# A change to a kernel

A Trainium2 kernel in Tile. Each change is traced through the code before it is run; then its result is given, and at the end why.

## The inputs

From the reference program:

~~~python
kernel_name = 'mk_conv_attn_hybrid_d2_conv_nhwc128_65abf6'
~~~

The reference program's inputs, by name, type and shape:

~~~text
x: float32 [16, 56, 56, 128]
L0_conv_w_qkv: float32 [128, 384]
L0_conv_pos_emb: float32 [13, 13]
L0_conv_w_out: float32 [128, 128]
L0_conv_b_out: float32 [128]
L1_attn_W: float32 [384, 128]
L1_attn_b: float32 [384]
L1_ffn_W: float32 [128, 128]
L1_ffn_V: float32 [128, 128]
L1_ffn_gamma: float32 [128]
L1_ffn_beta: float32 [128]
~~~

## The kernel

This version passes the check below. Parts that the changes do not touch are left out, as marked.

~~~python
import heapq
from contextlib import ExitStack
import concourse.bass as bass
import concourse.tile as tile
from concourse import mybir
from concourse.masks import make_identity
from concourse._compat import with_exitstack
F32 = mybir.dt.float32
AF = mybir.ActivationFunctionType
ALU = mybir.AluOpType
AX = mybir.AxisListType
WS = 7
DISP = 3
NEG = -1e30
HEADS, HD = 4, 32
ROW_PIECES = ((0, 3, 48), (48, 51, 5), (53, 0, 3))
U_ORDER = (7, 0, 1, 2, 3, 4, 5, 6)
KB = 8
WARM = 16
TOL2 = 2.0 ** -38
class Buf:
    def __init__(self, tag):
        self.tag = tag
        self.users = 0
class Step:
    def __init__(self, engine, cost, rank, emit, after, takes, drops, lag):
        self.engine, self.cost, self.rank, self.emit = engine, cost, rank, emit
        self.takes, self.drops, self.lag = takes, drops, lag
        self.then = []
        self.missing = 0
        for a in after:
            if a is not None:
                a.then.append(self)
                self.missing += 1
class Plan:
    HOP = 0.3
    def __init__(self, bufs):
        self.left = dict(bufs)
        self.steps = []
    def step(self, engine, cost, rank, emit, after=(), takes=(), drops=(), lag=None):
        s = Step(engine, cost, rank, emit, after, takes, drops, lag)
        for d in drops:
            d.users += 1
        self.steps.append(s)
        return s
    def emit(self):
        ready = {}
        events = []
        n = 0
        busy = {}
        done = 0
        def push(t, kind, s):
            nonlocal n
            n += 1
            heapq.heappush(events, (t, n, kind, s))
        for s in self.steps:
            ready.setdefault(s.engine, [])
            busy.setdefault(s.engine, False)
            if not s.missing:
                push(0.0, "ready", s)
        order = []
        while events:
            t = events[0][0]
            while events and events[0][0] <= t:
                _, _, kind, s = heapq.heappop(events)
                if kind == "ready":
                    ready[s.engine].append(s)
                elif kind == "idle":
                    busy[s.engine] = False
                else:
                    for d in s.drops:
                        d.users -= 1
                        if not d.users:
                            self.left[d.tag] += 1
                    for a in s.then:
                        a.missing -= 1
                        if not a.missing:
                            ready[a.engine].append(a)
            for e, steps in ready.items():
                if busy[e]:
                    continue
                best = None
                for s in steps:
                    if (best is None or s.rank < best.rank) and all(
                        self.left[d.tag] > 0 for d in s.takes
                    ):
                        best = s
                if best is None:
                    continue
                steps.remove(best)
                for d in best.takes:
                    self.left[d.tag] -= 1
                busy[e] = True
                order.append(best)
                best.start = t
                done += 1
                push(t + best.cost, "idle", best)
                lag = best.cost if best.lag is None else best.lag
                push(t + lag + self.HOP, "done", best)
        assert done == len(self.steps), (done, len(self.steps))
        self.span = t
        for s in order:
            s.emit()
@with_exitstack
def tile_conv_attn_hybrid(
    ctx: ExitStack,
    tc: tile.TileContext,
    x: bass.AP,
    w_qkv: bass.AP,
    pos_bias: bass.AP,
    w_out: bass.AP,
    b_out: bass.AP,
    attn_wT: bass.AP,
# ... lines 114 to 123 left out
):
    nc = tc.nc
    B, H, W, C = x.shape
    P = 128
    T = H * W
    CH = 2 * W
    NCH = T // CH
    G = 4
    NG = NCH // G
    NW = W // WS
    WT = WS * WS
    UT = NW * WT
    NU = H // WS
    const = ctx.enter_context(tc.tile_pool(name="const", bufs=1))
    dram = ctx.enter_context(
        tc.tile_pool(name="dram", bufs=1, space=bass.MemoryType.DRAM)
    )
    x3_d = dram.tile([B, T, C], F32, name="x3_d")
    xs_d = dram.tile([CH // KB, P, B, KB, NCH], F32, name="xs_d")
    ident = const.tile([P, P], F32, name="ident")
    make_identity(nc, ident)
    wqkv_sb = const.tile([P, 3 * P], F32, name="wqkv_sb")
    nc.sync.dma_start(wqkv_sb, w_qkv)
    gavg_sb = const.tile([P, P], F32, name="gavg_sb")
    nc.scalar.dma_start(gavg_sb, group_avg)
    wout_sb = const.tile([P, P], F32, name="wout_sb")
    nc.scalar.dma_start(wout_sb, w_out)
    bout_sb = const.tile([CH, C], F32, name="bout_sb")
    nc.scalar.dma_start(bout_sb, b_out.partition_broadcast(CH))
    awT_sb = const.tile([P, 3 * P], F32, name="awT_sb")
    nc.scalar.dma_start(awT_sb, attn_wT)
    bv_sb = const.tile([CH, C], F32, name="bv_sb")
    nc.scalar.dma_start(bv_sb, attn_b[2 * C : 3 * C].partition_broadcast(CH))
    fw_sb = const.tile([P, P], F32, name="fw_sb")
    nc.scalar.dma_start(fw_sb, ffn_w)
    fwT_sb = const.tile([P, P], F32, name="fwT_sb")
    nc.scalar.dma_start(fwT_sb, ffn_wT)
    fvT_sb = const.tile([P, P], F32, name="fvT_sb")
    nc.scalar.dma_start(fvT_sb, ffn_vT)
    gamma_sb = const.tile([P, 1], F32, name="gamma_sb")
    nc.scalar.dma_start(gamma_sb, gamma.unsqueeze(1))
    beta_sb = const.tile([P, 1], F32, name="beta_sb")
    nc.scalar.dma_start(beta_sb, beta.unsqueeze(1))
    causal_sb = const.tile([CH, CH], F32, name="causal_sb")
    nc.scalar.dma_start(causal_sb, causal)
    mhalf = const.tile([P, 1], F32, name="mhalf")
    nc.gpsimd.memset(mhalf, -0.5)
    bqk_sb = const.tile([P, 2], F32, name="bqk_sb")
    nc.scalar.dma_start(bqk_sb, attn_b[0 : 2 * C].rearrange("(i p) -> p i", p=P))
    bqk_neg = const.tile([P, 2], F32, name="bqk_neg")
    nc.vector.tensor_scalar(bqk_neg, bqk_sb, -1.0, None, ALU.mult)
    bqk_one = const.tile([P, 2], F32, name="bqk_one")
    nc.vector.tensor_scalar(bqk_one, bqk_sb, 1.0, None, ALU.add)
    mean_sb = const.tile([P, P], F32, name="mean_sb")
    nc.gpsimd.memset(mean_sb, 1.0 / C)
    fwc_sb = const.tile([P, P], F32, name="fwc_sb")
    fmean = const.tile([P, 1], F32, name="fmean")
# ... lines 181 to 185 left out
    awc_sb = const.tile([P, 3 * P], F32, name="awc_sb")
    fwTc_sb = const.tile([P, P], F32, name="fwTc_sb")
    with tc.tile_pool(name="ps_c", bufs=2, space=bass.MemoryType.PSUM) as ps_c:
        for w, to, n in ((awT_sb, awc_sb, 3 * P), (fwT_sb, fwTc_sb, P)):
            pc = ps_c.tile([P, n], F32, tag="c", name=f"pcm_{n}")
            nc.tensor.matmul(pc, mean_sb, w, start=True, stop=True)
            nc.vector.tensor_tensor(to, w, pc, ALU.subtract)
            nc.vector.tensor_scalar(to, to, float(C) ** 0.5, None, ALU.mult)
    wmask_sb = const.tile([P, 2, NW, WT], F32, name="wmask_sb")
    nc.sync.dma_start(wmask_sb, win_mask)
    pb_sb = const.tile([P, WT], F32, name="pb_sb")
    nc.gpsimd.memset(pb_sb, 0.0)
    nc.sync.dma_start(pb_sb[0:WT, :], pos_bias)
    nc.sync.dma_start(pb_sb[64 : 64 + WT, :], pos_bias)
    nc.vector.tensor_tensor(
        wmask_sb.rearrange("p a w k -> p (a w) k"),
        wmask_sb.rearrange("p a w k -> p (a w) k"),
        pb_sb.unsqueeze(1).to_broadcast([P, 2 * NW, WT]),
        ALU.add,
    )
    bst = const.tile([P, B * NG, 6], F32, name="bst")
    with ExitStack() as s1:
        keep = s1.enter_context(tc.tile_pool(name="keep", bufs=1))
        big = s1.enter_context(tc.tile_pool(name="big", bufs=1))
        work = s1.enter_context(tc.tile_pool(name="work", bufs=2))
        small = s1.enter_context(tc.tile_pool(name="small", bufs=4))
        psum = bass.MemoryType.PSUM
        ps_a = s1.enter_context(tc.tile_pool(name="ps_a", bufs=2, space=psum))
        ps_b = s1.enter_context(tc.tile_pool(name="ps_b", bufs=3, space=psum))
        ps_st = s1.enter_context(tc.tile_pool(name="ps_st", bufs=1, space=psum))
        BK = 512
        p_bufs = []
        for i in range(2):
            pb = keep.tile([P, 2, NW, 64], F32, name=f"p_buf{i}")
            nc.gpsimd.memset(pb, 0.0)
            p_bufs.append(pb)
        q_bufs = []
        for i in range(2):
            qb = keep.tile([P, UT + 64 - WT + 1], F32, name=f"q_buf{i}")
            nc.gpsimd.memset(qb, 0.0)
            q_bufs.append(qb)
        v_bufs = []
        for i in range(2):
            vb = keep.tile([CH, G, C + 1], F32, name=f"v_buf{i}")
            nc.gpsimd.memset(vb, 1.0)
            v_bufs.append(vb)
        xw_bufs = []
        for i in range(2):
            xb = keep.tile([P, NU, NW, 64], F32, name=f"xw_buf{i}")
            nc.gpsimd.memset(xb, 0.0)
            xw_bufs.append(xb)
        plan = Plan(
            {
                "a": 2,
                "b": 3,
                "xt": 3,
                "oT": 2,
                "xsT": 1,
                "kT": 2,
                "v": 2,
                "s": 2,
                "pT": 2,
                "xn": 2,
                "xnT": 2,
# ... lines 250 to 256 left out
        SLOT = 13.0
        def load(b, rank, after):
# ... lines 259 to 261 left out
            def emit():
                t["xt"] = big.tile([CH, NCH, C], F32, tag="xt", name=f"xt_{b}", bufs=3)
                for r in range(2):
                    for j, col, n in ROW_PIECES:
                        nc.sync.dma_start(
                            t["xt"][W * r + j : W * r + j + n], src[r, col : col + n]
                        )
            s = plan.step("SP", 1.0, rank, emit, after, takes=[buf], lag=10.0)
            return t, buf, s
        def transpose_group(pt, xg):
            for cc in range(G):
                nc.tensor.transpose(pt[:, cc, :], xg[:, cc, :], ident[:CH, :CH])
        def turned(b, t, loaded, free_xw, rank):
            xw = xw_bufs[b % 2]
            o = {"xw": xw}
            turns, copies = [], []
            R = 2 * G
            stats = []
            o["st"] = None
            for g in range(NG):
                bt = Buf("b")
                rk = rank + SLOT * 6.0 * g / NG
                def turn(g=g):
                    o[g] = ps_b.tile([P, G, CH], F32, tag="b", name=f"ptx_{b}_{g}")
                    transpose_group(o[g], t["xt"][:, G * g : G * (g + 1), :])
                def copy(g=g):
                    rows = o[g].rearrange("p c (r w j) -> p (c r) w j", r=2, w=NW)
                    y = R * g
                    while y < R * (g + 1):
                        u, i = divmod((y - DISP) % H, WS)
                        n = min(WS - i, R * (g + 1) - y)
                        dst = xw[:, u, :, 0:WT].rearrange("p w (i j) -> p i w j", i=WS)
                        nc.scalar.copy(
                            dst[:, i : i + n], rows[:, y - R * g : y - R * g + n]
                        )
                        y += n
                def stat(g=g):
                    if o["st"] is None:
                        o["st"] = small.tile(
                            [P, NG, 6], F32, tag="gst", name=f"gst_{b}", bufs=2
                        )
                    nc.vector.bn_stats(
                        o["st"][:, g, :], o[g].rearrange("p c t -> p (c t)")
                    )
                pe = plan.step("PE", 0.4, rk, turn, [loaded, *free_xw], takes=[bt])
                cp = plan.step("ACT", 0.75, rk, copy, [pe], drops=[bt])
                stats.append(plan.step("DVE", 0.63, rk, stat, [pe], drops=[bt]))
                turns.append(pe)
                copies.append(cp)
            rk = rank + SLOT * 6.0
            bg, bv, bb = Buf("b"), Buf("b"), Buf("b")
            def mean():
                o["mv"] = small.tile([P, 2], F32, tag="mv", name=f"mv_{b}", bufs=2)
                nc.vector.bn_aggr(o["mv"], o["st"].rearrange("p g s -> p (g s)"))
            def group_mean():
                o["pg"] = ps_b.tile([P, 1], F32, tag="b", name=f"pgm_{b}")
                nc.tensor.matmul(o["pg"], gavg_sb, o["mv"][:, 0:1], start=True, stop=True)
            def spread():
                o["gm"] = small.tile([P, 1], F32, tag="gm", name=f"gm_{b}", bufs=2)
                nc.vector.tensor_copy(o["gm"], o["pg"])
                d = small.tile([P, 1], F32, tag="gd", name=f"gd_{b}", bufs=2)
                nc.vector.tensor_scalar(d, o["pg"], o["mv"][:, 0:1], None, ALU.subtract)
                o["q"] = small.tile([P, 1], F32, tag="gq", name=f"gq_{b}", bufs=2)
                nc.vector.tensor_scalar(
                    o["q"], d, d, o["mv"][:, 1:2], ALU.mult, ALU.add
                )
            def group_var():
                o["pv"] = ps_b.tile([P, 1], F32, tag="b", name=f"pgv_{b}")
                nc.tensor.matmul(o["pv"], gavg_sb, o["q"], start=True, stop=True)
            def eps():
                o["ve"] = small.tile([P, 1], F32, tag="gve", name=f"gve_{b}", bufs=2)
                nc.vector.tensor_scalar(o["ve"], o["pv"], 1e-5, None, ALU.add)
            def root():
                o["rs"] = small.tile([P, 1], F32, tag="grs", name=f"grs_{b}", bufs=2)
                nc.gpsimd.tensor_tensor(o["rs"], o["ve"], mhalf, ALU.pow)
            def weights():
                o["ws"] = work.tile([P, 3 * P], F32, tag="ws", name=f"ws_{b}")
                nc.scalar.activation(o["ws"], wqkv_sb, AF.Copy, scale=o["rs"])
            def shift():
                o["pb"] = ps_b.tile([P, 3], F32, tag="b", name=f"pgb_{b}")
                for i in range(3):
                    nc.tensor.matmul(
                        o["pb"][:, i : i + 1],
                        o["ws"][:, i * P : (i + 1) * P],
                        o["gm"],
                        start=True,
                        stop=True,
                    )
            def biases():
                bias = small.tile([P, 3], F32, tag="gbias", name=f"gbias_{b}", bufs=2)
                o["bias"] = bias
                nc.vector.tensor_scalar(
                    bias[:, 0:1], o["pb"][:, 0:1], -(HD**-0.5), None, ALU.mult
                )
                nc.vector.tensor_scalar(
                    bias[:, 1:3], o["pb"][:, 1:3], -1.0, None, ALU.mult
                )
            s = plan.step("DVE", 0.4, rk, mean, stats)
            s = plan.step("PE", 0.1, rk, group_mean, [s], takes=[bg])
            s = plan.step("DVE", 0.7, rk, spread, [s], drops=[bg])
            s = plan.step("PE", 0.1, rk, group_var, [s], takes=[bv])
            s = plan.step("DVE", 0.2, rk, eps, [s], drops=[bv])
            s = plan.step("POOL", 0.6, rk, root, [s])
            ws = plan.step("ACT", 0.62, rk, weights, [s])
            s = plan.step("PE", 0.4, rk, shift, [ws], takes=[bb])
            s = plan.step("DVE", 0.35, rk, biases, [s], drops=[bb])
            return o, turns, [*copies, ws, s]
        def row_parts(u):
            y0 = WS * u + DISP
            if y0 + WS <= H:
                return ((0, y0, WS),)
            return ((0, y0, H - y0), (H - y0, 0, WS - (H - y0)))
        last_turn = [None, None]
        last_score = [None, None]
        def window_row(b, u, i, o, t, normed, oT_buf, rank):
            n = f"{b}_{u}"
            d = {}
            xr = o["xw"][:, u]
            xk = xr[:, :, 0:WT]
            bq, bk, bv = Buf("b"), Buf("b"), Buf("b")
            kT, v, s, pT = Buf("kT"), Buf("v"), Buf("s"), Buf("pT")
            asc, apt, apa = Buf("a"), Buf("a"), Buf("a")
            qT = q_bufs[i % 2]
            pr = p_bufs[i % 2]
            nb = 2 * NW
            def proj(j, key):
                d[key] = ps_b.tile([P, NW, WT], F32, tag="b", name=f"{key}_{n}")
                nc.tensor.matmul(
                    d[key], o["ws"][:, j * P : (j + 1) * P], xk, start=True, stop=True
                )
            def q_out():
                nc.scalar.activation(
                    qT[:, 0:UT],
                    d["pq"].rearrange("p w k -> p (w k)"),
                    AF.Identity,
                    bias=o["bias"][:, 0:1],
                    scale=HD**-0.5,
                )
            def k_out():
                d["kT"] = work.tile([P, UT], F32, tag="kT", name=f"kT_{n}")
                nc.scalar.activation(
                    d["kT"],
                    d["pk"].rearrange("p w k -> p (w k)"),
                    AF.Identity,
                    bias=o["bias"][:, 1:2],
                )
            def values():
                d["pv"] = ps_b.tile([P, NW // 2, P], F32, tag="b", name=f"pv_{n}")
                for w2 in range(NW // 2):
                    nc.tensor.matmul(
                        d["pv"][:, w2, :],
                        xr[:, 2 * w2 : 2 * w2 + 2, :].rearrange("p w k -> p (w k)"),
                        o["ws"][:, 2 * P : 3 * P],
                        start=True,
                        stop=True,
                    )
            def v_out():
                d["v"] = work.tile([P, NW // 2, P], F32, tag="v", name=f"v_{n}")
                nc.scalar.copy(d["v"], d["pv"])
            def scores():
                sc = ps_a.tile([P, 2, BK], F32, tag="a", name=f"sc_{n}")
                d["sc"] = sc
                for hh in range(2):
                    for w in range(NW):
                        for hp in range(2):
                            r = HD * (2 * hp + hh)
                            nc.tensor.matmul(
                                sc[64 * hh : 64 * hh + 64, hp, w * WT : (w + 1) * WT],
                                qT[r : r + HD, w * WT : w * WT + 64],
                                d["kT"][r : r + HD, w * WT : (w + 1) * WT],
                                start=True,
                                stop=True,
                            )
            def masked():
                d["s"] = work.tile([P, 2, NW, WT], F32, tag="s", name=f"s_{n}")
                mask = wmask_sb[:, 1 if u == NU - 1 else 0]
                nc.vector.tensor_tensor(
                    d["s"].rearrange("p h w k -> p h (w k)"),
                    d["sc"][:, :, 0:UT],
                    mask.rearrange("p w k -> p (w k)")
                    .unsqueeze(1)
                    .to_broadcast([P, 2, UT]),
                    ALU.add,
                )
                d["sf"] = d["s"].rearrange("p h w k -> p (h w) k")
            def maxima():
                d["mx"] = small.tile([P, nb], F32, tag="mx", name=f"mx_{n}")
                nc.vector.tensor_reduce(d["mx"], d["sf"], AX.X, ALU.max)
            def minus():
                nc.gpsimd.tensor_tensor(
                    d["sf"],
                    d["sf"],
                    d["mx"].unsqueeze(2).to_broadcast([P, nb, WT]),
                    ALU.subtract,
                )
            prf = pr.rearrange("p h w k -> p (h w) k")[:, :, 0:WT]
            def expo():
                nc.scalar.activation(prf, d["sf"], AF.Exp)
            def sums():
                d["sm"] = small.tile([P, nb], F32, tag="sm", name=f"sm_{n}")
                nc.vector.tensor_reduce(d["sm"], prf, AX.X, ALU.add)
                d["rc"] = small.tile([P, nb], F32, tag="rc", name=f"rc_{n}")
                nc.vector.reciprocal(d["rc"], d["sm"])
            def scaled():
                nc.gpsimd.tensor_tensor(
                    prf, prf, d["rc"].unsqueeze(2).to_broadcast([P, nb, WT]), ALU.mult
                )
            def turn():
                pt = ps_a.tile([P, 2, NW // 2, P], F32, tag="a", name=f"ptp_{n}")
                d["pt"] = pt
                for hp in range(2):
                    for w2 in range(NW // 2):
                        nc.tensor.transpose(
                            pt[:, hp, w2, :],
                            pr[:, hp, 2 * w2 : 2 * w2 + 2, :].rearrange(
                                "p w k -> p (w k)"
                            ),
                            ident,
                        )
            def turn_out():
                d["pT"] = work.tile([P, 2, NW // 2, P], F32, tag="pT", name=f"pT_{n}")
                nc.scalar.copy(d["pT"], d["pt"])
            def mix():
                pa = ps_a.tile([P, 2, BK], F32, tag="a", name=f"pa_{n}")
                d["pa"] = pa
                for w2 in range(NW // 2):
                    for h in range(HEADS):
                        for par in range(2):
                            a = 64 * par
                            nc.tensor.matmul(
                                pa[HD * h : HD * (h + 1), par, w2 * WT : (w2 + 1) * WT],
                                d["v"][a : a + WT, w2, HD * h : HD * (h + 1)],
                                d["pT"][
                                    a : a + WT, h // 2, w2, 64 * (h % 2) : 64 * (h % 2) + WT
                                ],
                                start=True,
                                stop=True,
                            )
            def mix_out():
                if "oT" not in t:
                    t["oT"] = big.tile([P, H, W], F32, tag="oT", name=f"oT_{b}", bufs=2)
                rows = t["oT"].rearrange("p y (w q j) -> p q w y j", w=NW // 2, q=2)
                for par in range(2):
                    src = d["pa"][:, par, 0 : UT // 2].rearrange(
                        "p (w i j) -> p w i j", w=NW // 2, i=WS
                    )
                    for i0, y0, m in row_parts(u):
                        nc.scalar.activation(
                            rows[:, par, :, y0 : y0 + m],
                            src[:, :, i0 : i0 + m],
                            AF.Identity,
                            bias=o["bias"][:, 2:3],
                        )
            st = plan.step
            pq = st("PE", 0.7, rank, lambda: proj(0, "pq"), [*normed, last_score[i % 2]], takes=[bq])
            q = st("ACT", 0.6, rank, q_out, [pq], drops=[bq])
            pk = st("PE", 0.67, rank, lambda: proj(1, "pk"), [pq], takes=[bk])
            k = st("ACT", 0.59, rank, k_out, [pk], takes=[kT], drops=[bk])
            pv = st("PE", 0.87, rank, values, [pk], takes=[bv])
            vo = st("ACT", 0.59, rank, v_out, [pv], takes=[v], drops=[bv])
            sc = st("PE", 1.8, rank, scores, [q, k, last_turn[i % 2]], takes=[asc], drops=[kT])
            last_score[i % 2] = sc
            m = st("DVE", 0.98, rank, masked, [sc], takes=[s], drops=[asc])
            m = st("DVE", 0.96, rank, maxima, [m])
            m = st("POOL", 1.5, rank, minus, [m])
            e = st("ACT", 0.88, rank, expo, [m], drops=[s])
            m = st("DVE", 1.22, rank, sums, [e])
            m = st("POOL", 1.52, rank, scaled, [m])
            tu = st("PE", 0.87, rank, turn, [m], takes=[apt])
            last_turn[i % 2] = tu
            tu = st("ACT", 1.01, rank, turn_out, [tu], takes=[pT], drops=[apt])
            mi = st("PE", 0.75, rank, mix, [tu, vo], takes=[apa], drops=[pT, v])
            takes = [oT_buf] if u == U_ORDER[0] else []
            return pv, st("ACT", 0.85, rank, mix_out, [mi], takes=takes, drops=[apa])
        last_pd = [None, None]
        chain = {"state": None, "kept": None}
        def layer_scale(t, g, d, key, rank, after):
            n = f"{key}{t['b']}_{g}"
            def stats():
                st6 = small.tile([CH, G, 6], F32, tag="lst", name=f"lst_{n}")
                d["st"] = st6
                for cc in range(G):
                    nc.vector.bn_stats(st6[:, cc, :], t["xt"][:, G * g + cc, :])
            def join():
                s6 = d["st"].rearrange("p c s -> p s c")
                dm = small.tile([CH, G], F32, tag="ld", name=f"ld_{n}")
                v = small.tile([CH, G], F32, tag="lv", name=f"lv_{n}")
                nc.gpsimd.tensor_tensor(dm, s6[:, 1], s6[:, 4], ALU.subtract)
                nc.gpsimd.tensor_tensor(v, s6[:, 2], s6[:, 5], ALU.add)
                nc.gpsimd.tensor_tensor(dm, dm, dm, ALU.mult)
                nc.gpsimd.tensor_scalar(dm, dm, C / 4.0, C * 1e-5, ALU.mult, ALU.add)
                nc.gpsimd.tensor_tensor(v, v, dm, ALU.add)
                d["rs"] = small.tile([CH, G], F32, tag="lrs", name=f"lrs_{n}")
                nc.gpsimd.tensor_tensor(
                    d["rs"], v, mhalf[:CH].to_broadcast([CH, G]), ALU.pow
                )
            def scale():
                d["xn"] = work.tile([CH, G, C], F32, tag="xn", name=f"xn_{n}")
                nc.gpsimd.tensor_tensor(
                    d["xn"],
                    t["xt"][:, G * g : G * (g + 1), :],
                    d["rs"].unsqueeze(2).to_broadcast([CH, G, C]),
                    ALU.mult,
                )
            def turn():
                d["pt"] = ps_b.tile([P, G, CH], F32, tag="b", name=f"pt_{n}")
                transpose_group(d["pt"], d["xn"])
            xn, bt = Buf("xn"), Buf("b")
            s = plan.step("DVE", 1.14, rank, stats, after)
            s = plan.step("POOL", 2.2, rank, join, [s])
            sc = plan.step("POOL", 1.04, rank, scale, [s], takes=[xn])
            s = plan.step("PE", 0.4, rank, turn, [sc], takes=[bt], drops=[xn])
            return s, bt, sc
        def token_group(b, g, i, t, turned_x, rows_done, oT_buf, rank):
            n = f"{b}_{g}"
# ... lines 577 to 580 left out
            def plus_bias():
                nc.gpsimd.tensor_tensor(
                    t["xt"][:, sl, :],
                    t["xt"][:, sl, :],
                    bout_sb.unsqueeze(1).to_broadcast([CH, G, C]),
                    ALU.add,
                )
            def project():
                d["po"] = ps_b.tile([CH, G, C], F32, tag="b", name=f"po_{n}")
                oTf = t["oT"].rearrange("p y w -> p (y w)")
                for cc in range(G):
                    c = G * g + cc
                    nc.tensor.matmul(
                        d["po"][:, cc, :],
                        oTf[:, c * CH : (c + 1) * CH],
                        wout_sb,
                        start=True,
                        stop=True,
                    )
            def plus_attention():
                nc.vector.tensor_tensor(
                    t["xt"][:, sl, :], d["po"], t["xt"][:, sl, :], ALU.add
                )
            bo = Buf("b")
            s0 = st("POOL", 1.28, rank - SLOT, plus_bias, [turned_x])
            s1 = st(
                "PE",
                0.9,
                rank,
# ... lines 610 to 613 left out
            )
            s = st("DVE", 0.7, rank, plus_attention, [s0, s1], drops=[bo])
            s, bt, scaled = layer_scale(t, g, d, "a", rank, [s])
            def x_out():
                d["xnT"] = work.tile([P, G, CH], F32, tag="xnT", name=f"xnT_{n}")
                nc.scalar.copy(d["xnT"], d["pt"])
            xnT = Buf("xnT")
            xo = st("ACT", 0.55, rank, x_out, [s], takes=[xnT], drops=[bt])
            def feature(j):
                key = f"f{j}"
                bp, r, f = Buf("b"), Buf("r"), Buf(key)
                def proj():
                    d[f"p{j}"] = ps_b.tile([P, G * CH], F32, tag="b", name=f"pqk{j}_{n}")
                    nc.tensor.matmul(
                        d[f"p{j}"],
                        awc_sb[:, j * P : (j + 1) * P],
                        d["xnT"].rearrange("p c t -> p (c t)"),
                        start=True,
                        stop=True,
                    )
                def relu():
                    d[f"r{j}"] = work.tile([P, G * CH], F32, tag="r", name=f"r{j}_{n}")
                    nc.scalar.activation(
                        d[f"r{j}"],
                        d[f"p{j}"],
                        AF.Relu,
                        bias=bqk_neg[:, j : j + 1],
                        scale=-1.0,
                    )
                def expo():
                    nc.scalar.activation(d[f"r{j}"], d[f"r{j}"], AF.Exp, scale=-1.0)
                def larger():
                    d[key] = work.tile([P, G, CH], F32, tag=key, name=f"{key}_{n}")
                    nc.vector.scalar_tensor_tensor(
                        d[key].rearrange("p c t -> p (c t)"),
                        d[f"p{j}"],
                        bqk_one[:, j : j + 1],
                        d[f"r{j}"],
                        ALU.add,
                        ALU.max,
                    )
                p = st("PE", 0.78, rank, proj, [xo], takes=[bp], drops=[xnT])
                s = st("ACT", 0.64, rank, relu, [p], takes=[r])
                s = st("ACT", 0.59, rank, expo, [s])
# ... lines 658 to 660 left out
            def values():
                d["pv"] = ps_b.tile([CH, G, C], F32, tag="b", name=f"plv_{n}")
                for cc in range(G):
                    nc.tensor.matmul(
                        d["pv"][:, cc, :],
                        d["xnT"][:, cc, :],
                        awc_sb[:, 2 * P : 3 * P],
                        start=True,
                        stop=True,
                    )
            def v_out():
                nc.vector.tensor_tensor(
                    v1[:, :, 0:C],
                    d["pv"],
                    bv_sb.unsqueeze(1).to_broadcast([CH, G, C]),
                    ALU.add,
                )
            bv = Buf("b")
            s = st("PE", 0.87, rank, values, [xo, last_pd[i % 2]], takes=[bv], drops=[xnT])
            vo = st("DVE", 0.66, rank, v_out, [s], drops=[bv])
            def turn_k():
                d["pk"] = ps_b.tile([CH, G, C], F32, tag="b", name=f"ptk_{n}")
                for cc in range(G):
                    nc.tensor.transpose(d["pk"][:, cc, :], d["f1"][:, cc, :], ident)
            def k_out():
                d["k"] = work.tile([CH, G, C], F32, tag="k", name=f"k_{n}")
                nc.scalar.copy(d["k"], d["pk"])
            bk, k, bA, A = Buf("b"), Buf("k"), Buf("b"), Buf("A")
            s = st("PE", 0.44, rank, turn_k, [fk], takes=[bk], drops=[bfk])
            ko = st("ACT", 0.59, rank, k_out, [s], takes=[k], drops=[bk])
            def products():
                d["pA"] = ps_b.tile([CH, G, CH], F32, tag="b", name=f"pA_{n}")
                for cc in range(G):
                    nc.tensor.matmul(
                        d["pA"][:, cc, :],
                        d["f1"][:, cc, :],
                        d["f0"][:, cc, :],
                        start=True,
                        stop=True,
                    )
            def A_out():
                d["A"] = work.tile([CH, G, CH], F32, tag="A", name=f"A_{n}")
                nc.vector.tensor_tensor(
                    d["A"],
                    d["pA"],
                    causal_sb.unsqueeze(1).to_broadcast([CH, G, CH]),
                    ALU.mult,
                )
            s = st("PE", 0.82, rank, products, [fq, fk], takes=[bA], drops=[bfk])
            Ao = st("DVE", 0.63, rank, A_out, [s], takes=[A], drops=[bA])
            apn = Buf("a")
            def attend(cc):
                c = G * g + cc
                if cc == 0:
                    d["pn"] = ps_a.tile([CH, 2, BK], F32, tag="a", name=f"pn_{n}")
                to = d["pn"][:, cc // 2, (C + 1) * (cc % 2) : (C + 1) * (cc % 2 + 1)]
                if c > 0:
                    nc.tensor.matmul(
                        to, d["f0"][:, cc, :], t["state"], start=True, stop=False
                    )
                nc.tensor.matmul(
                    to, d["A"][:, cc, :], v1[:, cc, :], start=c == 0, stop=True
                )
            def gather(cc):
                c = G * g + cc
                if c == 0:
                    t["pd"] = ps_st.tile([P, C + 1], F32, tag="st", name=f"pd_{b}")
                nc.tensor.matmul(
                    t["pd"],
                    d["k"][:, cc, :],
                    v1[:, cc, :],
                    start=c == 0,
                    stop=True,
                    skip_group_check=True,
                )
            def copy_state(cc):
                t["state"] = work.tile(
                    [P, C + 1], F32, tag="state", name=f"state_{b}_{G * g + cc}", bufs=2
                )
                nc.scalar.copy(t["state"], t["pd"])
            pns = []
            s = None
            for cc in range(G):
                takes = [apn] if cc == 0 else []
                drops = [bfq, A]
                pn = st(
                    "PE",
                    0.45,
                    rank,
# ... lines 750 to 753 left out
                )
                s = pn
                pns.append(pn)
                if G * g + cc == NCH - 1:
                    chain["state"] = None
                    continue
                gt = st(
                    "PE",
                    0.22,
                    rank,
                    lambda cc=cc: gather(cc),
                    [ko, vo, chain["kept"], pn],
                    drops=[k],
                )
# ... lines 768 to 772 left out
            def divisors():
                pn4 = d["pn"][:, :, 0 : 2 * (C + 1)].rearrange(
                    "p a (i c) -> p a i c", i=2
                )
                d["pn4"] = pn4
                den = small.tile([CH, 2, 2], F32, tag="den", name=f"den_{n}")
                nc.vector.tensor_scalar(den, pn4[:, :, :, C], 1e-6, None, ALU.add)
                d["rd"] = small.tile([CH, 2, 2], F32, tag="rd", name=f"rd_{n}")
                nc.vector.reciprocal(d["rd"], den)
            def update():
                for cc in range(G):
                    c = G * g + cc
                    nc.vector.scalar_tensor_tensor(
                        t["xt"][:, c, :],
                        d["pn4"][:, cc // 2, cc % 2, 0:C],
                        d["rd"][:, cc // 2, cc % 2 : cc % 2 + 1],
                        t["xt"][:, c, :],
                        ALU.mult,
                        ALU.add,
                    )
            s = st("DVE", 0.36, rank, divisors, pns)
            up = st("DVE", 1.4, rank, update, [s, scaled], drops=[apn])
            s, bt, scaled = layer_scale(t, g, df, "f", rank, [up])
            def xs_out():
                if "xsT" not in t:
                    t["xsT"] = big.tile([P, CH, NCH], F32, tag="xsT", name=f"xsT_{b}")
                nc.scalar.copy(
                    t["xsT"][:, :, sl], df["pt"].rearrange("p c j -> p j c")
                )
            def whole():
                d["pw"] = ps_b.tile([P, G * CH], F32, tag="b", name=f"pw_{n}")
                nc.tensor.matmul(
                    d["pw"], fwTc_sb, t["xsT"][:, :, sl], start=True, stop=True
                )
            def batch_stats():
                nc.vector.bn_stats(bst[:, b * NG + g, :], d["pw"])
            bw = Buf("b")
            takes = [t["xs_buf"]] if g == 0 else []
            xs = st("ACT", 0.55, rank, xs_out, [s], takes=takes, drops=[bt])
            s = st("PE", 0.78, rank, whole, [xs], takes=[bw], drops=[t["xs_buf"]])
            st("DVE", 0.63, rank, batch_stats, [s], drops=[bw])
            return up, xs, scaled
        def store(b, t, xt_buf, done, rank):
            dst = x3_d[b].rearrange("(c r w) ch -> r w c ch", r=2, w=W)
            def emit():
                for r in range(2):
                    for j, col, n in ROW_PIECES:
                        nc.sync.dma_start(
                            dst[r, col : col + n], t["xt"][W * r + j : W * r + j + n]
                        )
            plan.step("SP", 1.0, rank, emit, done, drops=[xt_buf], lag=10.0)
# ... lines 824 to 840 left out
        for b in range(B):
# ... lines 842 to 851 left out
            for s, u in enumerate(U_ORDER):
                pv, rows[u] = window_row(
                    b, u, b * NU + s, o, t, normed, oT_buf, base + SLOT * s
                )
                readers.append(pv)
            free_xw[b % 2] = readers
            ups, xss, scs = [], [], []
            for g in range(NG):
                need = {(y - DISP) % H // WS for y in range(2 * G * g, 2 * G * (g + 1))}
                up, xs, sc = token_group(
                    b,
                    g,
# ... lines 864 to 869 left out
                )
                ups.append(up)
                xss.append(xs)
                scs.append(sc)
            end = base + SLOT * (NU + 4)
            store(b, t, xt_buf, [*ups, *scs], end)
# ... lines 876 to 878 left out
        bmv = const.tile([P, 2], F32, name="bmv")
        nc.vector.bn_aggr(bmv, bst.rearrange("p g s -> p (g s)"))
        bsc = const.tile([P, 1], F32, name="bsc")
        nc.vector.tensor_scalar(bsc, bmv[:, 1:2], 1e-5, None, ALU.add)
        nc.gpsimd.tensor_tensor(bsc, bsc, mhalf, ALU.pow)
        nc.vector.tensor_tensor(bsc, bsc, gamma_sb, ALU.mult)
        bsh = const.tile([P, 1], F32, name="bsh")
        nc.vector.tensor_tensor(bsh, bmv[:, 0:1], bsc, ALU.mult)
        nc.vector.tensor_tensor(bsh, beta_sb, bsh, ALU.subtract)
        fws = const.tile([P, P], F32, name="fws")
        nc.vector.tensor_scalar(fws, fwc_sb, bsc, None, ALU.mult)
        ptw = ps_b.tile([P, P], F32, tag="b", name="ptw")
        nc.tensor.transpose(ptw, fws, ident)
        fwsT = const.tile([P, P], F32, name="fwsT")
        nc.vector.tensor_copy(fwsT, ptw)
    SEG = NCH
    NJ = CH // KB
    GB = B // 2
    NCOL = GB * SEG
    Q4 = 4 * SEG
    NQ = B // 4
# ... lines 900 to 907 left out
    with ExitStack() as s2:
        rin = s2.enter_context(tc.tile_pool(name="rin", bufs=3))
        ryo = s2.enter_context(tc.tile_pool(name="ryo", bufs=2))
        rst = s2.enter_context(tc.tile_pool(name="rst", bufs=1))
        psum = bass.MemoryType.PSUM
        ps_s = s2.enter_context(tc.tile_pool(name="ps_s", bufs=6, space=psum))
        ps_o = s2.enter_context(tc.tile_pool(name="ps_o", bufs=2, space=psum))
        y0 = rst.tile([P, B, SEG], F32, name="y0")
        yend = rst.tile([P, B, SEG], F32, name="yend")
        nc.gpsimd.memset(y0, 0.0)
        def load_block(m, n):
            xs = rin.tile([P, B, KB, SEG], F32, tag="xs", name=f"xs_{n}_{m}")
            nc.sync.dma_start(xs, xs_d[m])
            return xs
        def inputs(xs, g, k, ns, n):
            bank = ps_s.tile([P, 2, GB, ns], F32, tag="s", name=f"sd_{n}_{g}")
# ... lines 924 to 934 left out
        def step(z, y_prev, y):
            with tc.high_priority():
                if y_prev is not None:
                    nc.tensor.matmul(
                        z, fvT_sb, y_prev, start=False, stop=True, skip_group_check=True
                    )
                nc.scalar.activation(y, z, AF.Sigmoid, bias=bsh)
        def warm_up():
# ... lines 943 to 945 left out
            for j in range(first, CH, 2):
# ... lines 947 to 950 left out
                for i in range(2):
                    for g in range(2):
                        if j + i == CH - 1:
                            y = y0[:, GB * g : GB * (g + 1), 1:SEG]
                        else:
                            yw = ryo.tile(
# ... lines 957 to 961 left out
        def segments(n):
            prev = [y0[:, GB * g : GB * (g + 1), :] for g in range(2)]
            for m in range(NJ):
                xs = load_block(m, n)
                x3 = rin.tile([Q4, NQ, KB, C], F32, tag="x3", name=f"x3_{n}_{m}")
                nc.sync.dma_start(x3, x3_q[:, :, KB * m : KB * (m + 1), :])
                y = ryo.tile([P, KB, B, SEG], F32, tag="y", name=f"y_{n}_{m}")
                o = ryo.tile([Q4, NQ, KB, C], F32, tag="o", name=f"o_{n}_{m}")
                for k in range(0, KB, 2):
                    banks = [inputs(xs, g, k, SEG, f"{n}{m}_{k}") for g in range(2)]
                    for i in range(2):
# ... lines 973 to 976 left out
                        po = ps_o.tile([Q4, NQ, C], F32, tag="o", name=f"pot_{n}{m}_{k + i}")
                        for q in range(NQ):
                            nc.tensor.transpose(
# ... lines 980 to 982 left out
                                ),
                                ident,
                            )
                        nc.vector.tensor_tensor(
# ... lines 987 to 993 left out
        d = rst.tile([P, B, SEG - 1], F32, name="seam")
# ... lines 995 to 999 left out
        cnt = rst.tile([P, 1], F32, name="seam_count")
        nc.vector.tensor_reduce(cnt, d, AX.XY, ALU.add)
        ones = rst.tile([P, 1], F32, name="ones")
        nc.vector.memset(ones, 1.0)
        pc = ps_o.tile([1, 1], F32, tag="o", name="pc")
        nc.tensor.matmul(pc, cnt, ones, start=True, stop=True)
        bad = rst.tile([1, 1], mybir.dt.int32, name="bad")
# ... lines 1007 to 1034 left out
def _arrays(inputs):
    import numpy as np
    a = {k: np.asarray(v) for k, v in inputs.items()}
    idx = np.array([[i, j] for i in range(WS) for j in range(WS)])
    rel = idx[None, :, :] - idx[:, None, :] + WS - 1
# ... lines 1040 to 1053 left out
    arrays.update(_constants())
    return {f"in_{k}_dram": np.ascontiguousarray(v) for k, v in arrays.items()}
def _program(arrays):
    import concourse.bacc as bacc
    nc = bacc.Bacc("TRN2", target_bir_lowering=False, num_devices=1)
    args = [
        nc.dram_tensor(n, a.shape, mybir.dt.from_np(a.dtype), kind="ExternalInput").ap()
        for n, a in arrays.items()
    ]
    shape = arrays["in_x_dram"].shape
    args.append(nc.dram_tensor("out_0_dram", shape, F32, kind="ExternalOutput").ap())
    with tile.TileContext(nc) as tc:
        tile_conv_attn_hybrid(tc, *args)
    return nc
def kernel(**inputs):
    from concourse.bass_utils import run_bass_kernel_spmd as run
    arrays = _arrays(inputs)
    r = run(_program(arrays), [arrays], core_ids=[0])
    return r.results[0]["out_0_dram"]
~~~

## The check

Each version is built for the chip and then run in the instruction-level simulator with its race detector on. The run must end, and the outputs must be finite and agree with the reference within bounds. A version can fail by a data race, a semaphore race, a deadlock, NaN or inf, wrong values, a read of memory that it has not written, or a refusal by the build. The simulator fills memory that was never written with NaN and refuses most reads of bytes that still belong to an earlier tile. Tile gives a tile its slot at its first write; tiles of one tag take their slots in the order in which the code first writes them, while other ready work may be reordered; a deadlock over slots is found when the kernel is built.

## Change 1, to the kernel above

~~~diff
--- before.py
+++ after.py
@@ -214,6 +214,9 @@
         ps_b = s1.enter_context(tc.tile_pool(name="ps_b", bufs=3, space=psum))
         ps_st = s1.enter_context(tc.tile_pool(name="ps_st", bufs=1, space=psum))
         BK = 512
+        NQ2 = 64 + WT
+        for i in range(2):
+            nc.vector.memset(ps_a.tile([P, 2, BK], F32, tag="a", name=f"clear_{i}"), 0.0)
         p_bufs = []
         for i in range(2):
             pb = keep.tile([P, 2, NW, 64], F32, name=f"p_buf{i}")
@@ -221,8 +224,7 @@
             p_bufs.append(pb)
         q_bufs = []
         for i in range(2):
-            qb = keep.tile([P, UT + 64 - WT + 1], F32, name=f"q_buf{i}")
-            nc.gpsimd.memset(qb, 0.0)
+            qb = keep.tile([P, UT], F32, name=f"q_buf{i}")
             q_bufs.append(qb)
         v_bufs = []
         for i in range(2):
@@ -391,7 +393,7 @@
                 )
             def q_out():
                 nc.scalar.activation(
-                    qT[:, 0:UT],
+                    qT,
                     d["pq"].rearrange("p w k -> p (w k)"),
                     AF.Identity,
                     bias=o["bias"][:, 0:1],
@@ -426,8 +428,8 @@
                         for hp in range(2):
                             r = HD * (2 * hp + hh)
                             nc.tensor.matmul(
-                                sc[64 * hh : 64 * hh + 64, hp, w * WT : (w + 1) * WT],
-                                qT[r : r + HD, w * WT : w * WT + 64],
+                                sc[64 * hh : 64 * hh + WT, hp, w * WT : (w + 1) * WT],
+                                qT[r : r + HD, w * WT : (w + 1) * WT],
                                 d["kT"][r : r + HD, w * WT : (w + 1) * WT],
                                 start=True,
                                 stop=True,
@@ -472,15 +474,15 @@
                 for hp in range(2):
                     for w2 in range(NW // 2):
                         nc.tensor.transpose(
-                            pt[:, hp, w2, :],
-                            pr[:, hp, 2 * w2 : 2 * w2 + 2, :].rearrange(
+                            pt[:, hp, w2, 0:NQ2],
+                            pr[0:NQ2, hp, 2 * w2 : 2 * w2 + 2, :].rearrange(
                                 "p w k -> p (w k)"
                             ),
-                            ident,
+                            ident[0:NQ2, 0:NQ2],
                         )
             def turn_out():
                 d["pT"] = work.tile([P, 2, NW // 2, P], F32, tag="pT", name=f"pT_{n}")
-                nc.scalar.copy(d["pT"], d["pt"])
+                nc.scalar.copy(d["pT"][..., 0:NQ2], d["pt"][..., 0:NQ2])
             def mix():
                 pa = ps_a.tile([P, 2, BK], F32, tag="a", name=f"pa_{n}")
                 d["pa"] = pa
~~~

### Trace

1. The hunks, in order.
- H1: adds `NQ2 = 64 + WT` = 113, and two VectorE memsets of fresh `ps_a` tiles `clear_0`, `clear_1`, tag "a", shape [128, 2, 512] fp32, 2 banks each.
- H2: `q_buf{i}` shrinks from [P, UT+16] to [P, UT]; its GpSimd memset goes.
- H3: `q_out` writes the whole `qT` in place of `qT[:, 0:UT]`.
- H4: the `scores` matmuls write partitions `64*hh : 64*hh + WT` of `sc` (tag "a") and take 49 columns of `qT` in place of 64.
- H5: the `turn` transposes read `pr[0:113]`, write `pt[:, hp, w2, 0:113]` (tag "a"), and use `ident[0:113, 0:113]`.
- H6: `turn_out` copies only columns 0:113 of `pt` into `pT` (tag "pT").

2. Sizes. `ROW_PIECES` covers 48+5+3 = 56 columns, so W = 56. `U_ORDER` has 8 entries, so NU = 8 and H = 56. NW = 8, WT = 49, UT = 392, CH = 112, NCH = 28, NG = 7. PSUM: `ps_a` 2 slots × 2 banks, `ps_b` 3 × 1, `ps_st` 1, for 8 banks in all. The clear tiles have the size of `sc`, so the total does not grow.

3. H1, legality and slots. A VectorE fp32 write into PSUM is a 4-byte write, which the Trainium skill's page "PSUM — Partial Sum Buffer" lists as allowed for that engine. `clear_0` takes one slot of tag "a" at its memset and `clear_1` takes the other. Neither has a reader, so each is released after its memset. Can the `Plan` count `"a": 2` deadlock against them? The memsets wait on nothing, and they are written before any plan step is emitted, so both slots come free before the first `sc` needs one. Their VectorE neighbours are the `wmask_sb` add and the first `bn_stats`, which touch other memory. The zeros belong to `clear_0` and `clear_1`, not to any later tile of the tag.

4. H2 and H3, who writes `qT`. `q_out` writes all 128 partitions × 392 columns from `pq` [P, 8, 49] flattened to 392, so the shapes agree. In `scores`, w = 0 reads columns 0:49, w = 4 reads 196:245, and w = 7 reads 343:392, which ends at UT. The old read for w = 7 ran to 407 and needed the padding and the memset. The new one stays inside what `q_out` wrote, and `sc = st("PE", ..., scores, [q, k, ...])` emits it after `q`. The removed memset carried only its own write-before-write edge to `q_out`. This hunk is closed.

5. H4, what `scores` writes. The stationary operand is `qT[r:r+32, 49 columns]`, so M = 49, and the moving operand is [32, 49]. With hh = 0, the output is partitions 0:49, with r = 0 into bank hp = 0 and r = 64 into bank hp = 1. With hh = 1, the output is partitions 64:113, with r = 32 and r = 96. Output starts are 0 and 64, as before. Row tiles 0 and 32 share bank 0 but write quadrants 0-1 and 2-3, and 49 partitions still span two quadrants each, so no two row tiles meet in one bank × quadrant. Each matmul has `start=True`, so nothing accumulates. Written under `sc_{n}`: partitions 0-48 and 64-112, columns 0:392 of both banks. Partitions 49-63 and 113-127 are not written by any instruction under that name. Before the change, M = 64 covered 0-63 and 64-127, which is all 128.

6. The first reader of `sc` is `masked`, unchanged:
`d["sc"][:, :, 0:UT]` into `d["s"]` [P, 2, NW, WT].
This read spans all 128 partitions. Does anything fill partitions 49-63 and 113-127 of `sc` first? The same PSUM page states that bytes a `first_mm` matmul does not write keep their old data, with only the bits cleared, and that inactive partitions of a written quadrant are left untouched. So the matmuls do not fill them.

7. The trips. The first window row (b = 0, u = 7, `sc_0_7`) is the first plan tile of tag "a", since `pt`, `pa` and `pn` all depend on an earlier `sc`. It takes a slot last written by `clear_0` or `clear_1`. The read covers 30 partitions × 2 banks × 392 columns whose bytes were written under the clear tile. They hold 0.0, but they still belong to an earlier tile, and the simulator refuses such a read. In a middle trip and the last trip (u = 6), the slot was last used by a `ptp`, `pa` or `pn` tile. `pn` writes 112 partitions × 258 columns and `pa` writes 128 × 196, so the stale bytes are then foreign data as well. The fault is met on the first `masked`, whichever slot is given, on every schedule.

8. H5. The input is `pr[0:113, hp, 2 windows × 64]` = [113, 128], the output is [128, 113], and the identity is [113, 113]. This has the same form as `transpose_group` with `ident[:CH, :CH]`: the identity size equals the input's partition count. The output is fp32, at offset `w2*128` within bank hp, and ends at most at column 3×128+113 = 497 < 512. `pr` is memset whole, and `expo` and `scaled` write `prf` on all 128 partitions. Rows 49-63 of `pr` come from the stale score rows. After the transpose they sit in columns 49-63 of `pt`, and each such column depends only on its own row if the transpose moves data without arithmetic. The Trainium skill does not say how a NaN there would spread in the simulator. That question lies downstream of step 7.

9. H6. `turn_out` reads `pt[..., 0:113]`, exactly the columns H5 writes, on all 128 partitions. `mix` reads `pT[a : a + WT, h // 2, w2, 64*(h%2) : 64*(h%2) + WT]`, which is columns 0:49 or 64:113, inside the copied range. Columns 113-127 of `pT` are never read. The passing code does not show `...` indexing on a tile, and the printed lines do not settle whether the builder takes it. The Trainium skill does not say, so no verdict rests on it.

10. Left-out lines (the rest of the plan's pool table, `load`, `store_inputs`, the tail of `turned`) are not touched by the diff and do not decide any step above. Within the printed `window_row`, no step stands between `scores` and `masked`: `m = st("DVE", 0.98, rank, masked, [sc], ...)`.

11. Weighing. Space, slot order and operand shapes close in steps 2-5, 8 and 9. The certain fault is the read in `masked` of partitions 49-63 and 113-127 of `sc_0_7`, which the narrowed matmuls no longer write and which the clear memsets wrote under other tiles. It comes ahead of any NaN or value effect in later trips. A refusal by the build over the new indexing form is possible but not shown by any line. The forecast is that the build succeeds and the simulator stops at the first `masked` on a read of bytes that still belong to an earlier tile.

Verdict before the run: it reads memory that it has not written, or goes out of bounds (chance of passing: 7 in 100).

### Result

The version read memory that it had not written, or went out of bounds.

~~~text
RuntimeError: Attempt to read data for psum tensor sc_0_7_379 (id: 29) accessed memory that's potentially conflicting with
  - clear_0_149 (line 219, id: 3)
~~~

## Trying a fix

Steps 6 and 7 found this fault. `sc_0_7_379` is the first `scores` tile, read by `masked`; `clear_0_149` is the tile that line 219 zeroed. A repair must write partitions 49-63 and 113-127 under each `sc` name, so the clear moves into `scores`.

~~~diff
--- before.py
+++ after.py
@@ -216,6 +216,4 @@
         BK = 512
         NQ2 = 64 + WT
-        for i in range(2):
-            nc.vector.memset(ps_a.tile([P, 2, BK], F32, tag="a", name=f"clear_{i}"), 0.0)
         p_bufs = []
         for i in range(2):
@@ -424,4 +422,5 @@
                 sc = ps_a.tile([P, 2, BK], F32, tag="a", name=f"sc_{n}")
                 d["sc"] = sc
+                nc.vector.memset(sc[:, :, 0:UT], 0.0)
                 for hh in range(2):
                     for w in range(NW):
~~~

The memset covers all that `masked` reads, and the narrowed matmuls overwrite their 49 rows with `start=True`, leaving zeros in the gaps. Those rows stay finite if `win_mask` is finite there, and `mix` uses none of their columns. The slot count is unchanged. The new risk is a VectorE first write to tag "a", which waits for a slot; its earlier users are emitted before it, so a deadlock is unlikely. Chance of passing: 87 in 100.

The patched version passed the check.

The run confirms that the memset in `scores` gives `masked` written bytes under each `sc` name; the patched version was not run on a chip. The patch cures the fault and keeps the narrowing. It gives up the one-time clear: every window row now has a VectorE memset before its matmuls, which the `Plan` costs do not count. "A repair must write" is false: the chain from `masked` could instead read only written partitions.

## Why change 1 failed

The deciding rule is the checker's: most reads of bytes that still belong to an earlier tile are refused, and the VectorE read in `masked` is one of them. The kernel before the change wrote `64 * hh : 64 * hh + 64`, which covered every partition under the name of `sc` itself.

Likely only the checker objects (not run on a chip). The Trainium skill's page "PSUM — Partial Sum Buffer" states that bytes a matmul does not write keep their old data. Here that data is zeros or earlier finite results, and `mix` reads only columns 0:49 and 64:113 of `pT`.

The trace in hindsight. The forecast was right, and steps 6 and 7 decided it.

Step 4 is false in "carried only its own write-before-write edge to `q_out`". The removed memset was also the writer of columns 392:407, which the old `scores` read for w = 7, so a read-after-write edge went with it. The narrowed read makes that loss harmless.

Step 3's "The memsets wait on nothing" is not shown. The later PSUM pools fill all 8 banks, so they reuse the two of `ps_c`; if `ps_a` lies there, a clear memset waits for the last use of the `ps_c` tiles. Those uses come earlier and need no slot of tag "a", so the conclusion on deadlock stands.

Step 7 guessed the last user of the slot in later trips; the plan's order was not worked out. Step 9's doubt over `...` indexing is settled, since the build accepted it. Step 8's NaN doubt does not arise in the patched version, which keeps those transposes and passed. Step 10 is wrong to list the tail of `turned` among the left-out lines, since `turned` is printed whole, and no printed line names `store_inputs`; neither slip bears on the verdict.

To carry over. When a matmul's output is narrowed to fewer PSUM partitions, compare the partitions written under that tile's name with those of every reader. A memset on an earlier tile of the same tag does not count as a write of the new tile.
